# A change to a kernel

A Trainium2 kernel in raw Bass. Each change is traced through the code before it is run; then its result is given, and at the end why.

## The inputs

The reference program's inputs, by name, type and shape:

~~~text
x: float32 [32, 64, 256]
ctx_2048: float32 [32, 64, 256]
mask_1xSxS2_ff0: float32 [1, 64, 64]
L0_attn_Wq: float32 [256, 256]
L0_attn_Wk: float32 [256, 128]
L0_attn_Wv: float32 [256, 128]
L0_attn_Wo: float32 [256, 256]
L0_attn_lam_q1: float32 [8]
L0_attn_lam_k1: float32 [8]
L0_attn_lam_q2: float32 [8]
L0_attn_lam_k2: float32 [8]
L0_attn_g: float32 [16]
L0_xattn_W: float32 [64, 64]
L0_ffn_select_weight: float32 [8, 256, 8]
L0_ffn_select_mean_diff: float32 [8, 256]
L0_ffn_imp_center: float32 [8]
L0_ffn_imp_slope: float32 [8]
L0_ffn_lora_update: float32 [8, 256, 8]
L0_ffn_lora_degen: float32 [8, 256, 8]
L0_ffn_bias_w: float32 [8, 256]
L0_ffn_debias_w: float32 [8, 256]
L1_attn_A_log: float32 [32]
L1_attn_D: float32 [32]
L1_attn_B_w: float32 [64, 256]
L1_attn_B_b: float32 [64]
L1_attn_C_w: float32 [64, 256]
L1_attn_C_b: float32 [64]
L1_attn_dt_w: float32 [32, 256]
L1_attn_dt_b: float32 [32]
L1_attn_out_w: float32 [256, 256]
L1_attn_out_b: float32 [256]
L1_xattn_Wq: float32 [256, 2048]
L1_xattn_bq: float32 [2048]
L1_xattn_Wk: float32 [256, 512]
L1_xattn_bk: float32 [512]
L1_xattn_Wv: float32 [256, 512]
L1_xattn_bv: float32 [512]
L1_xattn_Wo: float32 [2048, 256]
L1_xattn_qn_w: float32 [128]
L1_xattn_kn_w: float32 [128]
L1_ffn_Wg: float32 [8, 256, 256]
L1_ffn_Wu: float32 [8, 256, 256]
L1_ffn_Wd: float32 [8, 256, 256]
L1_ffn_Ga: float32 [2, 256, 64]
L1_ffn_Gb: float32 [2, 64, 256]
L1_ffn_Ua: float32 [2, 256, 64]
L1_ffn_Ub: float32 [2, 64, 256]
L1_ffn_Da: float32 [2, 256, 64]
L1_ffn_Db: float32 [2, 64, 256]
L1_ffn_Wr: float32 [256, 8]
L1_ffn_temperature: float32 [1]
~~~

## The kernel

This version passes the check below. Parts that the changes do not touch are left out, as marked.

~~~python
import math
from contextlib import ExitStack
import numpy as np
import concourse.bass as bass
from concourse import mybir
F32 = mybir.dt.float32
F32R = mybir.dt.float32r
BF16 = mybir.dt.bfloat16
ALU = mybir.AluOpType
ACT = mybir.ActivationFunctionType
AX = mybir.AxisListType
P = 128
BATCH, SEQ, E = 32, 64, 256
TILES = BATCH * SEQ // P
PAIRS = TILES // 2
KC = E // P
# ... lines 17 to 45 left out
        self.core = core
# ... lines 47 to 110 left out
def differential_attention(core):
    nc, dram, ps, ident = core.nc, core.dram, core.psum, core.ident
    with ExitStack() as scope:
# ... lines 114 to 141 left out
        loaded = sem("loaded")
# ... lines 143 to 152 left out
        LOADS = 9 * 16
        block = scope.enter_context(nc.Block())
        def pipeline(eng, turn):
            first, last = 1, TILES - 3
            for t in range(-3, first):
                turn(t, lambda k: 0 <= k < TILES)
            with eng.Fori(first, last) as t:
                turn(t, lambda k: True)
            for t in range(last, TILES + 1):
                turn(t, lambda k: 0 <= k < TILES)
        def started(t, first):
            return not isinstance(t, int) or t >= first
        @block.sync
        def _(sp):
            for out, src in ((w_qk[:], chunked(dram["da_w_qk"])), (w_v[:], chunked(dram["da_w_v"])), (rotary[:], dram["rotary"]),
# ... lines 168 to 170 left out
                sp.dma_start(out, src).then_inc(loaded, 16)
            sp.wait_ge(loaded, LOADS)
# ... lines 173 to 180 left out
            def turn(t, valid):
                if valid(t):
                    pool.wait_ge(v_kept, t + 1)
                    if started(t, 1):
                        pool.wait_ge(heads_psum, 2 * t)
                    if started(t, -1) and valid(t + 1):
                        pool.wait_ge(keys_ready, t + 2)
                    for half in range(2):
                        rows = slice(64 * half, 64 * half + 64)
                        done = nc.gpsimd.tensor_copy(values[rows, :, :, half * 17:half * 17 + D_DV],
                                                     kept[rows, t].rearrange("p b (h d) -> p b h d", d=D_DV))
                    done.then_inc(values_ready, 1)
                if valid(t + 2):
                    pool.wait_ge(rot_ready, t + 3)
                    if valid(t):
                        pool.wait_ge(values_ready, t + 1)
                    nc.gpsimd.tensor_tensor(
                        keys[:], rot[:, None, 2 * P:3 * P].to_broadcast([P, D_HEADS // 2, P]),
                        head_mask[:, :, None].to_broadcast([P, D_HEADS // 2, P]), ALU.mult).then_inc(keys_ready, 1)
# ... lines 200 to 248 left out
        def _(dve):
            ln.on_vector(dve)
            nc.vector.memset(rms_eps[:], RMS_EPS)
            dve.wait_ge(loaded, LOADS)
# ... lines 253 to 272 left out
            def turn(t, valid):
# ... lines 274 to 309 left out
                if valid(t):
                    dve.wait_ge(heads_rows, t + 1)
                    for r in range(2):
                        nc.vector.reciprocal(pair(inv[:, r]), sums[r]).then_inc(inv_ready, 1)
# ... lines 314 to 328 left out
        def _(pe):
            pe.wait_ge(loaded, LOADS)
# ... lines 331 to 427 left out
PARTS = 3
# ... lines 429 to 431 left out
RING = 3
V_COLS = 32
SELU_SCALE, SELU_ALPHA = 1.0507009873554805, 1.6732632423543772
def feature_attention(core):
    nc, dram, ps, ident = core.nc, core.dram, core.psum, core.ident
    with ExitStack() as scope:
# ... lines 438 to 461 left out
        loaded, padded, consts_set, cleared_values, scaled_rstd = (sem(n) for n in ("loaded", "padded", "consts_set", "cleared_values", "scaled_rstd"))
# ... lines 463 to 473 left out
        LOADS, STORES = 2 * PARTS * 16, 2 * PARTS * 16
        block = scope.enter_context(nc.Block())
        def pipeline(eng, turn):
            first, last = 1, TILES - RING
            exists = lambda k: 0 <= k < TILES
            for t in range(-RING, first):
                turn(t, lambda d: (t + d) % RING, lambda d: (t + d) // RING, exists)
            with eng.Fori(0, (last - first) // RING) as i:
                for r in range(RING):
                    turn(RING * i + (first + r), lambda d: (first + r + d) % RING, lambda d: i + (first + r + d) // RING, lambda k: True)
            for t in range(last, TILES + 1):
                turn(t, lambda d: (t + d) % RING, lambda d: (t + d) // RING, exists)
        assert (TILES - RING - 1) % RING == 0
        def started(t, first):
            return not isinstance(t, int) or t >= first
        @block.sync
        def _(sp):
            sp.dma_start(ident_bf[:], dram["ident_bf"]).then_inc(loaded, 16)
            sp.dma_start(w_out[:], dram["fa_w_out"]).then_inc(loaded, 16)
# ... lines 493 to 515 left out
            def turn(t, ring, rounds, valid):
                if valid(t + 3):
                    if started(t, 0):
                        sp.wait_ge(values_psum, t + 1)
                    load_context(t + 3, ring(3))
                if valid(t):
                    max_to_stack(t, ring(0), 1)
                if valid(t + 2):
                    load(t, ring(2), rounds(2))
                if valid(t + 3):
                    store(t, ring(3))
                if valid(t + 1):
                    max_to_stack(t + 1, ring(1), 0)
            pipeline(sp, turn)
        @block.vector
        def _(dve):
# ... lines 532 to 541 left out
            def divide(tile, b):
# ... lines 543 to 545 left out
                nc.vector.reciprocal(inv[:], view[:, :, C_HD]).then_inc(inv_ready, 1)
# ... lines 547 to 551 left out
            def turn(t, ring, rounds, valid):
                if valid(t + 3) and started(t, -2):
                    dve.wait_ge(split_done, t + 3)
                    ln.normalise(rows[:], t + 3).then_inc(rows_ready, 1)
                for b in range(2):
                    for g in range(4):
                        if valid(t + 1):
                            maximum(t + 1, b, 2 * g)
                            maximum(t + 1, b, 2 * g + 1)
                        if g == 1 and b == 0 and valid(t - 1):
                            divide(t - 1, 1)
                        if g == 1 and b == 1 and valid(t):
                            divide(t, 0)
                if valid(t - 1):
                    dve.wait_ge(x_ready, t)
                    nc.vector.bn_stats(core.row_stats[:, t - 1, :], core.x[:, t - 1, :]).then_inc(stats_done, 1)
# ... lines 568 to 570 left out
        def _(act):
# ... lines 572 to 578 left out
            def split_high(n, slot, round):
                act.wait_ge(rows_ready, n + 1)
                act.wait_ge(context_ready[slot], 16 * round + 16)
                if started(n, RING):
                    act.wait_ge(stored[slot], STORES * round)
                for kind, source in enumerate((rows[:], context[:, slot])):
                    nc.scalar.copy(parts[:, slot, kind, 0], source).then_inc(high_ready, 1)
# ... lines 586 to 600 left out
            def turn(t, ring, rounds, valid):
# ... lines 602 to 607 left out
                if valid(t + 3):
                    split_high(t + 3, ring(3), rounds(3))
# ... lines 610 to 641 left out
        def _(pool):
# ... lines 643 to 671 left out
            def turn(t, ring, rounds, valid):
                if valid(t + 3):
                    split(t + 3, ring(3))
                if valid(t + 1):
                    split_max(t + 1, 0)
                if valid(t - 1):
                    pool.wait_ge(selu_ready, t)
                    nc.gpsimd.tensor_tensor(selu[:], above[:], negative[:], ALU.add).then_inc(selu_sum, 1)
                    pool.wait_ge(selu_sum, t)
                    nc.gpsimd.tensor_tensor(core.x[:, t - 1, :], core.x[:, t - 1, :], selu[:], ALU.add).then_inc(x_ready, 1)
                if valid(t + 1):
                    split_max(t + 1, 1)
            pipeline(pool, turn)
        @block.tensor
        def _(pe):
            pe.wait_ge(loaded, 32)
            pe.wait_ge(padded, 2 * RING * 16)
            def score_for_max(tile, slot, round, b, h):
                if (b, h) == (0, 0):
                    pe.wait_ge(stacked[slot], LOADS * round + LOADS)
# ... lines 692 to 733 left out
            def turn(t, ring, rounds, valid):
                def heads(b, g):
                    if valid(t + 1):
                        score_for_max(t + 1, ring(1), rounds(1), b, 2 * g)
                        score_for_max(t + 1, ring(1), rounds(1), b, 2 * g + 1)
# ... lines 739 to 766 left out
                if valid(t):
                    mix(t, ring(0), 0, 1)
                heads(1, 1)
                if valid(t + 1):
                    if valid(t - 1):
                        pe.wait_ge(channels_read, t)
                    elif valid(t):
                        pe.wait_ge(max_rows_ready, 2 * t + 2)
                    turn_max(t + 1, 0)
                if valid(t):
                    turn_mixed(t, 0)
                heads(1, 2)
                if valid(t + 1):
                    pe.wait_ge(context_ready[ring(1)], 16 * rounds(1) + 16)
                    pe.wait_ge(max_rows_ready, 2 * t + 3)
                    for k in range(2):
                        done = nc.tensor.transpose(ps[:, 7, k * P:(k + 1) * P], context[:, ring(1), k * P:(k + 1) * P], ident[:])
                    done.then_inc(values_psum, 1)
                heads(1, 3)
                if valid(t):
                    mix(t, ring(0), 1, 0)
            pipeline(pe, turn)
F_N, F_S, F_H = 8, 8, 8
F_SEL, F_UPD = F_N * F_S, F_N * F_H
F_IN = F_SEL + F_N + F_UPD
F_MEAN, F_UPD_AT = F_SEL, F_SEL + F_N
F_ROWS = 96
EXP_LIMIT = 87.0
def selected_update(core):
    nc, dram, ps, ident = core.nc, core.dram, core.psum, core.ident
    with ExitStack() as scope:
        sb = lambda name, shape, dt=F32: scope.enter_context(nc.sbuf_tensor(f"ff_{name}", shape, dt))
        sem = lambda name: core.sem(f"ff_{name}")
        ln = RowNorm(core, "ff", scope)
        w_in = sb("w_in", [P, KC, F_IN])
        debias = sb("debias", [P, KC, F_N])
        w_back = sb("w_back", [P, E])
        center, slope, first = sb("center", [P, F_N]), sb("slope", [P, F_N]), sb("first", [P, F_N])
        ones = sb("ones", [P, P])
        shift_parts, shift = sb("shift_parts", [P, KC, F_IN]), sb("shift", [P, F_IN])
        xn, xT = sb("xn", [P, 2, E]), sb("xT", [P, 2, E])
        proj = sb("proj", [P, TILES, F_IN])
        squares = sb("squares", [P, TILES, F_SEL])
        raw, dist, gate, hot = (sb(name, [P, TILES, F_N]) for name in ("raw", "dist", "gate", "hot"))
        length, best, pick, keep, move = (sb(name, [P, TILES]) for name in ("length", "best", "pick", "keep", "move"))
        chosen = sb("chosen", [P, 2, F_ROWS])
        chosenT = sb("chosenT", [P, 2, P])
        moved = sb("moved", [P, 2, E])
        loaded, zeroed, shift_step, shift_psum, shift_ready = (sem(n) for n in ("loaded", "zeroed", "shift_step", "shift_psum", "shift_ready"))
        xn_ready, xT_psum, xT_ready, projected, proj_ready = (sem(n) for n in ("xn_ready", "xT_psum", "xT_ready", "projected", "proj_ready"))
        squares_ready, gate_step, z_ready, gate_exp, hot_ready, moves = (sem(n) for n in ("squares_ready", "gate_step", "z_ready", "gate_exp", "hot_ready", "moves"))
        chosen_ready, bias_ready, turned, chosenT_ready, moved_ready, back, x_ready, stats_done = (
            sem(n) for n in ("chosen_ready", "bias_ready", "turned", "chosenT_ready", "moved_ready", "back", "x_ready", "stats_done"))
        LOADS = 6 * 16
        by_update = lambda a, width: a.rearrange("p (n s) -> p n s", s=width)
        def pipeline(eng, turn, before):
            first, last = 2, TILES - before
# ... lines 824 to 834 stand in the diff
        block = scope.enter_context(nc.Block())
        @block.sync
        def _(sp):
            for out, src in ((w_in[:], chunked(dram["ff_w_in"])), (debias[:], chunked(dram["ff_debias"])), (w_back[0:F_ROWS], dram["ff_w_back"]),
                             (center[:], dram["ff_center"]), (slope[:], dram["ff_slope"]), (first[:], dram["ff_first"])):
                sp.dma_start(out, src).then_inc(loaded, 16)
            sp.wait_ge(loaded, LOADS)
        @block.gpsimd
        def _(pool):
            nc.gpsimd.memset(chosen[:], 0.0).then_inc(zeroed, 1)
            pool.wait_ge(zeroed, 1)
            pool.wait_ge(hot_ready, 1)
            def turn(t, place, valid):
                if valid(t + 2):
                    if started(t, 0):
                        pool.wait_ge(turned, t + 1)
                    nc.gpsimd.tensor_copy(chosen[:, place(2), F_UPD:F_UPD + F_N], hot[:, t + 2, :]).then_inc(bias_ready, 1)
            pipeline(pool, turn, 2)
        @block.scalar
        def _(act):
            act.preload_act_table_set(EXP_LN)
            ln.on_scalar(act)
            def project(t, place, valid):
                if valid(t + 1):
                    act.wait_ge(xT_psum, t + 2)
                    nc.scalar.copy(xT[:, place(1)], ps[:, place(1), 0:E]).then_inc(xT_ready, 1)
                if isinstance(t, int) and t == -1:
                    act.wait_ge(shift_psum, 1)
                    nc.scalar.copy(shift[:], ps[:, 7, 0:F_IN]).then_inc(shift_ready, 1)
            pipeline(act, project, 1)
            act.wait_ge(proj_ready, TILES)
            nc.scalar.activation(squares[:], proj[:, :, 0:F_SEL], ACT.Square).then_inc(squares_ready, 1)
            act.wait_ge(z_ready, 1)
            nc.scalar.activation(gate[:], raw[:], ACT.Exp).then_inc(gate_exp, 1)
            act.wait_ge(moves, 2)
            def turn(t, place, valid):
                if valid(t + 1):
                    act.wait_ge(turned, t + 2)
                    nc.scalar.copy(chosenT[0:F_ROWS, place(1)], ps[0:F_ROWS, place(1), 0:P]).then_inc(chosenT_ready, 1)
                    if started(t, 1):
                        act.wait_ge(x_ready, t)
                    nc.scalar.activation(moved[:, place(1)], core.x[:, t + 1, :], ACT.Identity, bias=move[:, bass.ts(t + 1, 1)],
                                         scale=keep[:, bass.ts(t + 1, 1)]).then_inc(moved_ready, 1)
            pipeline(act, turn, 1)
        @block.vector
        def _(dve):
            ln.on_vector(dve)
            nc.vector.memset(ones[:], 1.0).then_inc(shift_step, 1)
            dve.wait_ge(ln.ready, 1)
            def project(t, place, valid):
                if valid(t + 2):
                    if started(t, 0):
                        dve.wait_ge(xT_psum, t + 1)
                    ln.normalise(xn[:, place(2)], t + 2).then_inc(xn_ready, 1)
                if isinstance(t, int) and t == -1:
                    dve.wait_ge(loaded, LOADS)
# ... lines 891 to 912 left out
            nc.vector.reciprocal(dist[:], dist[:]).then_inc(gate_step, 1)
            dve.wait_ge(squares_ready, 1)
            nc.vector.tensor_reduce(raw[:], squares[:].rearrange("p t (n s) -> p t n s", s=F_S), AX.X, ALU.add).then_inc(gate_step, 1)
            dve.wait_ge(gate_step, 5)
            nc.vector.tensor_tensor(raw[:], raw[:], dist[:], ALU.mult).then_inc(gate_step, 1)
            dve.wait_ge(gate_step, 6)
            nc.vector.tensor_tensor(raw[:], every(center), raw[:], ALU.subtract).then_inc(gate_step, 1)
            dve.wait_ge(gate_step, 7)
            nc.vector.tensor_tensor(raw[:], raw[:], every(slope), ALU.mult).then_inc(gate_step, 1)
            dve.wait_ge(gate_step, 8)
            nc.vector.tensor_scalar(raw[:], raw[:], EXP_LIMIT, None, ALU.min).then_inc(z_ready, 1)
# ... lines 924 to 926 left out
            nc.vector.reciprocal(gate[:], gate[:]).then_inc(gate_step, 1)
# ... lines 928 to 933 left out
            nc.vector.tensor_tensor(gate[:], gate[:], every(first), ALU.mult).then_inc(gate_step, 1)
# ... lines 935 to 946 left out
            def turn(t, place, valid):
                if valid(t + 2):
                    if started(t, 0):
                        dve.wait_ge(turned, t + 1)
                    nc.vector.tensor_tensor(by_update(chosen[:, place(2), 0:F_UPD], F_H), by_update(proj[:, t + 2, F_UPD_AT:], F_H),
                                            hot[:, t + 2, :, None].to_broadcast([P, F_N, F_H]), ALU.mult).then_inc(chosen_ready, 1)
                if valid(t):
                    dve.wait_ge(back, t + 1)
                    dve.wait_ge(moved_ready, t + 1)
                    nc.vector.tensor_tensor(core.x[:, t, :], moved[:, place(0)], ps[:, 2 + place(0), 0:E], ALU.add).then_inc(x_ready, 1)
                    dve.wait_ge(x_ready, t + 1)
                    nc.vector.bn_stats(core.row_stats[:, t, :], core.x[:, t, :]).then_inc(stats_done, 1)
# ... lines 959 to 961 left out
        def _(pe):
            def project(t, place, valid):
# ... lines 964 to 968 left out
                if isinstance(t, int) and t == -1:
                    pe.wait_ge(loaded, LOADS)
# ... lines 971 to 983 left out
            def turn(t, place, valid):
                if valid(t + 1):
                    pe.wait_ge(chosen_ready, t + 2)
                    pe.wait_ge(bias_ready, t + 2)
                    nc.tensor.transpose(ps[0:F_ROWS, place(1), 0:P], chosen[:, place(1)], ident[:]).then_inc(turned, 1)
                if valid(t):
                    pe.wait_ge(chosenT_ready, t + 1)
                    if started(t, 2):
                        pe.wait_ge(x_ready, t - 1)
                    nc.tensor.matmul(ps[:, 2 + place(0), 0:E], chosenT[0:F_ROWS, place(0)], w_back[0:F_ROWS], start=True, stop=True).then_inc(back, 1)
# ... lines 994 to 997 left out
def state_space(core):
    nc, dram, ps, ident = core.nc, core.dram, core.psum, core.ident
    with ExitStack() as scope:
# ... lines 1001 to 1020 left out
        loaded = sem("loaded")
# ... lines 1022 to 1028 left out
        LOADS = 10 * 16
        by_head = lambda a: a.rearrange("p (h d) -> p h d", d=S_HD)
        per_head = lambda a: a[:, :, None].to_broadcast([P, S_HEADS, S_HD])
        def pipeline(eng, turn, before):
            first = 3
            rounds = (TILES - before - first) // 2
            exists = lambda k: 0 <= k < TILES
            for t in range(-before, first):
                turn(t, lambda d: (t + d) % 2, exists)
            with eng.Fori(0, rounds) as i:
                for r in range(2):
                    turn(2 * i + (first + r), lambda d: (first + r + d) % 2, lambda k: True)
            for t in range(first + 2 * rounds, TILES + 1):
                turn(t, lambda d: (t + d) % 2, exists)
        def started(t, first):
            return not isinstance(t, int) or t >= first
        block = scope.enter_context(nc.Block())
        @block.sync
        def _(sp):
            for out, src in ((w_bc[:], chunked(dram["ss_w_bc"])), (w_dt[:], chunked(dram["ss_w_dt"])), (w_out[:], chunked(dram["ss_w_out"])),
# ... lines 1049 to 1051 left out
                sp.dma_start(out, src).then_inc(loaded, 16)
            sp.wait_ge(loaded, LOADS)
        @block.gpsimd
        def _(pool):
            pool.wait_ge(loaded, LOADS)
# ... lines 1057 to 1061 left out
            def turn(t, place, valid):
                if valid(t + 2):
                    if started(t, 0):
                        pool.wait_ge(level_psum, t + 1)
                    nc.gpsimd.tensor_tensor(inputs[:, place(2)].rearrange("p m (h d) -> p m h d", d=S_HD),
                                            by_head(xn_kept[:, t + 2, :])[:, None].to_broadcast([P, LEVELS, S_HEADS, S_HD]),
                                            decay_dt[:, t + 2, :, :, None].to_broadcast([P, LEVELS, S_HEADS, S_HD]), ALU.mult).then_inc(inputs_ready, 1)
                if valid(t + 1):
                    if started(t, 1):
                        pool.wait_ge(y_psum, t)
                    nc.gpsimd.tensor_tensor(by_head(own_rows[:, place(1)]), by_head(xn_kept[:, t + 1, :]), per_head(own[:, t + 1, :]),
                                            ALU.mult).then_inc(own_ready, 1)
            pipeline(pool, turn, 2)
        @block.scalar
        def _(act):
            act.preload_act_table_set(EXP_LN)
            ln.on_scalar(act)
            act.wait_ge(loaded, LOADS)
# ... lines 1080 to 1101 left out
            def turn(t, place, valid):
                if valid(t):
                    act.wait_ge(y_psum, t + 1)
                    nc.scalar.copy(yT[:, place(0)], ps[:, 6, 0:E]).then_inc(yT_ready, 1)
            pipeline(act, turn, 2)
        @block.vector
        def _(dve):
            ln.on_vector(dve)
            dve.wait_ge(ln.ready, 1)
            def project(t, place, valid):
# ... lines 1112 to 1116 left out
                if isinstance(t, int) and t == 0:
                    dve.wait_ge(loaded, LOADS)
# ... lines 1119 to 1141 left out
            def turn(t, place, valid):
                if valid(t):
                    if started(t, 1):
                        dve.wait_ge(sums_ready, t)
                    dve.wait_ge(level_psum, t + 1)
                    nc.vector.tensor_tensor(outputs[:].rearrange("p m (h d) -> p m h d", d=S_HD),
                                            ps[:, 3 * place(0):3 * place(0) + 3, :].rearrange("p k (m h d) -> p (k m) h d", m=2, d=S_HD),
                                            decay[:, t, :, :, None].to_broadcast([P, LEVELS, S_HEADS, S_HD]), ALU.mult).then_inc(outputs_ready, 1)
                    dve.wait_ge(outputs_ready, t + 1)
                    nc.vector.tensor_tensor(sums[:, place(0)], outputs[:, 0:LEVELS // 2], outputs[:, LEVELS // 2:], ALU.add).then_inc(sums_ready, 1)
                if valid(t + 2):
                    nc.vector.tensor_tensor(level_scores[:, place(2)], pairs[:], scoresT[:, t + 2, None, :].to_broadcast([P, LEVELS, P]),
                                            ALU.mult).then_inc(level_ready, 1)
                if valid(t - 1):
                    dve.wait_ge(out_psum, t)
                    dve.wait_ge(biased, TILES)
                    nc.vector.tensor_tensor(core.x[:, t - 1, :], core.x[:, t - 1, :], ps[:, 7, 0:E],
                                            ALU.add).then_inc(x_ready, 1)
                    dve.wait_ge(x_ready, t)
                    nc.vector.bn_stats(core.row_stats[:, t - 1, :], core.x[:, t - 1, :]).then_inc(stats_done, 1)
# ... lines 1162 to 1164 left out
        def _(pe):
            def project(t, place, valid):
# ... lines 1167 to 1171 left out
                if isinstance(t, int) and t == -1:
                    pe.wait_ge(loaded, LOADS)
# ... lines 1174 to 1194 left out
            def turn(t, place, valid):
                if valid(t + 1):
                    pe.wait_ge(level_ready, t + 2)
                    pe.wait_ge(inputs_ready, t + 2)
                    if started(t, 1):
                        pe.wait_ge(outputs_ready, t)
                    for m in range(LEVELS):
                        done = nc.tensor.matmul(ps[:, 3 * place(1) + m // 2, (m % 2) * E:(m % 2 + 1) * E], level_scores[:, place(1), m],
                                                inputs[:, place(1), m], start=True, stop=True)
                    done.then_inc(level_psum, 1)
                if valid(t - 1):
                    pe.wait_ge(yT_ready, t)
                    if started(t, 2):
                        pe.wait_ge(x_ready, t - 1)
                    for c in range(KC):
                        done = nc.tensor.matmul(ps[:, 7, 0:E], yT[:, place(-1), c * P:(c + 1) * P], w_out[:, c],
                                                start=(c == 0), stop=(c == KC - 1))
                    done.then_inc(out_psum, 1)
                if valid(t):
                    pe.wait_ge(own_ready, t + 1)
                    pe.wait_ge(sums_ready, t + 1)
                    for c in range(KC):
                        columns = slice(c * P, (c + 1) * P)
                        y = ps[:, 6, columns]
                        nc.tensor.matmul(y, own_rows[:, place(0), columns], ident[:], start=True, stop=False)
                        for m in range(LEVELS // 2):
                            done = nc.tensor.matmul(y, sums[:, place(0), m, columns], ident[:], start=False, stop=(m == LEVELS // 2 - 1))
                    done.then_inc(y_psum, 1)
# ... lines 1223 to 1225 left out
Q_COLS, KV_COLS = G_HEADS * G_HD, G_KV * G_HD
# ... lines 1227 to 1231 left out
def grouped_attention(core):
    nc, dram, ps, ident = core.nc, core.dram, core.psum, core.ident
    with ExitStack() as scope:
# ... lines 1235 to 1237 left out
        raw = sb("raw", [P, KC * Q_COLS])
# ... lines 1239 to 1257 left out
        loaded, w_q_loaded, w_o_loaded, consts_set, zeroed = (sem(n) for n in ("loaded", "w_q_loaded", "w_o_loaded", "consts_set", "zeroed"))
# ... lines 1259 to 1269 left out
        LOADS = 9 * 16
        HALF = G_HEADS // 2
        block = scope.enter_context(nc.Block())
        def pipeline(eng, turn):
            first, last = 1, TILES - 2
            for t in range(-2, first):
                turn(t, lambda k: 0 <= k < TILES)
            with eng.Fori(first, last) as t:
                turn(t, lambda k: True)
            for t in range(last, TILES + 1):
                turn(t, lambda k: 0 <= k < TILES)
        def started(t, first):
            return not isinstance(t, int) or t >= first
        @block.sync
        def _(sp):
            ctx_rows = chunked(dram["ctxT"])
            for g in range(G_KV):
                columns = slice(g * G_CHUNK, (g + 1) * G_CHUNK)
                sp.dma_start(raw[:].rearrange("p (c q) -> p c q", c=KC)[:, :, columns], chunked(dram["ga_w_q"])[:, :, columns]).then_inc(w_q_loaded, 16)
            for out, src in ((bias_q[:], dram["ga_bias_q"].to_broadcast([P, Q_COLS])),
# ... lines 1290 to 1293 left out
                sp.dma_start(out, src).then_inc(loaded, 16)
            def turn(t, valid):
                if valid(t + 1):
                    if started(t, 0):
                        sp.wait_ge(k_psum, t + 1)
                    sp.dma_start(ctxT_k[:], ctx_rows[:, :, bass.ts(t + 1, P)]).then_inc(ctx_k_ready, 16)
                if valid(t):
                    if started(t, 1):
                        sp.wait_ge(v_psum, t)
                    sp.dma_start(ctxT_v[:], ctx_rows[:, :, bass.ts(t, P)]).then_inc(ctx_v_ready, 16)
                if isinstance(t, int) and t == -1:
                    sp.wait_ge(w_q_split, KC)
                    sp.dma_start(raw[:].rearrange("p (h e) -> p h e", e=E), chunked(dram["ga_w_o"])).then_inc(w_o_loaded, 16)
            pipeline(sp, turn)
            sp.wait_ge(ctx_v_ready, 16 * TILES)
            sp.wait_ge(loaded, LOADS)
        @block.gpsimd
        def _(pool):
            nc.gpsimd.memset(values[:], 0.0).then_inc(zeroed, 1)
            pool.wait_ge(zeroed, 1)
            def turn(t, valid):
                if valid(t + 1):
                    pool.wait_ge(k_ready, t + 2)
                    nc.gpsimd.tensor_tensor(k_squares[:], k_raw[:], k_raw[:], ALU.mult).then_inc(k_squared, 1)
                if valid(t + 1):
                    for half in range(2):
                        heads = slice(HALF * half, HALF * (half + 1))
                        columns = slice(HALF * G_HD * half, HALF * G_HD * (half + 1))
                        pool.wait_ge(q_invs, 2 * t + (half + 3))
                        nc.gpsimd.tensor_tensor(q_scaled[:, columns].rearrange("p (h d) -> p h d", d=G_HD), q[:, columns].rearrange("p (h d) -> p h d", d=G_HD),
                                                q_inv[:, heads, None].to_broadcast([P, HALF, G_HD]), ALU.mult).then_inc(q_scaled_ready, 1)
                if isinstance(t, int) and t == -1:
                    pool.wait_ge(w_o_highs, 1)
                    nc.gpsimd.tensor_tensor(w_o_low[:], raw[:].rearrange("p (h e) -> p h e", e=E), w_o_high[:].bitcast(F32), ALU.subtract).then_inc(w_o_split, 1)
            pipeline(pool, turn)
        @block.scalar
        def _(act):
            act.preload_act_table_set(EXP_LN)
            ln.on_scalar(act)
            act.wait_ge(loaded, LOADS)
# ... lines 1334 to 1395 left out
        def _(dve):
# ... lines 1397 to 1400 left out
            for c in range(KC):
                weights = raw[:, c * Q_COLS:(c + 1) * Q_COLS]
# ... lines 1403 to 1405 left out
            dve.wait_ge(loaded, LOADS)
# ... lines 1407 to 1427 left out
            def turn(t, valid):
# ... lines 1429 to 1448 left out
                if isinstance(t, int) and t == -1:
                    dve.wait_ge(w_o_loaded, 16)
                    nc.vector.tensor_copy(w_o_high[:], raw[:].rearrange("p (h e) -> p h e", e=E)).then_inc(w_o_highs, 1)
# ... lines 1452 to 1454 left out
                if valid(t):
# ... lines 1456 to 1458 left out
                    nc.vector.reciprocal(inv[:], total[:]).then_inc(inv_ready, 1)
# ... lines 1460 to 1484 left out
        def _(pe):
            pe.wait_ge(loaded, LOADS)
# ... lines 1487 to 1601 left out
M_EXPERTS, M_FF = 8, 256
M_RANK, M_LORA = 64, 2
# ... lines 1604 to 1607 left out
def mixture(core):
    nc, dram, ps, ident = core.nc, core.dram, core.psum, core.ident
    with ExitStack() as scope:
# ... lines 1611 to 1613 left out
        RAW, LAG, MATRICES = 4, 2, 3
        GATE, UP, DOWN = range(MATRICES)
        raw = sb("raw", [P, RAW, MATRICES, KC, M_FF])
        w_high, w_low = (sb(name, [P, M_EXPERTS, MATRICES, KC, M_FF], F32R) for name in ("w_high", "w_low"))
        w_route = sb("w_route", [P, KC, M_EXPERTS])
        temperature, first = sb("temperature", [P, 1]), sb("first", [P, M_EXPERTS])
# ... lines 1620 to 1625 left out
        with ExitStack() as early:
            lora_a, lora_b = (early.enter_context(nc.sbuf_tensor(f"mo_{name}", [M_RANK, MATRICES, M_LORA, M_FF], F32))
                              for name in ("lora_a", "lora_b"))
        mid_high, mid_low = sb("mid_high", [P, 4, FT, 2 * P], F32R), sb("mid_low", [P, 4, FT, 2 * P], F32R)
        loaded, folded_psum, folded, xn_ready, xT_psum, xT_ready, xT_highs, xT_lows, routed, logits_ready, route_step, inverted = (
            sem(n) for n in ("loaded", "folded_psum", "folded", "xn_ready", "xT_psum", "xT_ready", "xT_highs", "xT_lows", "routed",
                             "logits_ready", "route_step", "inverted"))
        raw_loaded, w_highs, w_lows = core.sems("mo_raw_loaded", RAW), sem("w_highs"), sem("w_lows")
        gate_arg, gate_exp, dists, near_exp, zone_exp, mix_ready = (
            sem(n) for n in ("gate_arg", "gate_exp", "dists", "near_exp", "zone_exp", "mix_ready"))
        wide_psum, silu_ready, mid_ready, mid_highs, mid_lows, down_psum, added, stored = (
            sem(n) for n in ("wide_psum", "silu_ready", "mid_ready", "mid_highs", "mid_lows", "down_psum", "added", "stored"))
        LOADS = 5 * 16
        MIDS = M_EXPERTS * FT
        ADDS = 2 * M_EXPERTS
        EXPERT_LOADS = 16 * MATRICES
        def turns(eng, turn):
            turn(0, lambda k: k >= 0)
            with eng.Fori(1, PAIRS) as i:
                turn(i, lambda k: True)
        block = scope.enter_context(nc.Block())
        @block.sync
        def _(sp):
            for out, src in ((w_route[:], chunked(dram["mo_w_route"])), (temperature[:], dram["mo_temperature"].to_broadcast([P, 1])),
                             (first[:], dram["ff_first"]), (lora_a[:], dram["mo_lora_a"]), (lora_b[:], dram["mo_lora_b"])):
                sp.dma_start(out, src).then_inc(loaded, 16)
            for e in range(M_EXPERTS):
                if e >= RAW:
                    sp.wait_ge(w_lows, MATRICES * (e - RAW + 1))
                for k, name in enumerate(("gate", "up", "down")):
                    sp.dma_start(raw[:, e % RAW, k], chunked(dram[f"mo_w_{name}"][e])).then_inc(raw_loaded[e % RAW], 16)
            for e in range(M_EXPERTS - RAW, M_EXPERTS):
                sp.wait_ge(raw_loaded[e % RAW], EXPERT_LOADS * (e // RAW + 1))
            sp.wait_ge(loaded, LOADS)
            rows = dram["out"].rearrange("(t p) e -> p t e", p=P)
            with sp.Fori(0, PAIRS) as i:
                sp.wait_ge(added, ADDS * i + ADDS)
                sp.dma_start(rows[:, bass.ts(i, 2), :], core.x[:, bass.ts(i, 2), :]).then_inc(stored, 16)
            sp.wait_ge(stored, 16 * PAIRS)
        @block.gpsimd
        def _(pool):
            with pool.Fori(0, TILES // QUAD) as i:
                for u in range(QUAD):
                    t = QUAD * i + u
                    pool.wait_ge(xT_highs, t + 1)
                    nc.gpsimd.tensor_tensor(xT_low[:, :, bass.ts(t, P)], xT[:, u].rearrange("p (c t) -> p c t", c=KC),
                                            xT_high[:, :, bass.ts(t, P)].bitcast(F32), ALU.subtract).then_inc(xT_lows, 1)
            for e in range(M_EXPERTS):
                for k in range(MATRICES):
                    pool.wait_ge(w_highs, MATRICES * e + (k + 1))
                    nc.gpsimd.tensor_tensor(w_low[:, e, k], raw[:, e % RAW, k], w_high[:, e, k].bitcast(F32), ALU.subtract).then_inc(w_lows, 1)
        @block.scalar
        def _(act):
            act.preload_act_table_set(EXP_LN)
            ln.on_scalar(act)
            with act.Fori(0, TILES // QUAD) as i:
                for u in range(QUAD):
                    act.wait_ge(xT_psum, QUAD * i + (u + 1))
                    nc.scalar.copy(xT[:, u], ps[:, u, 0:E]).then_inc(xT_ready, 1)
                act.wait_ge(routed, QUAD * i + QUAD)
                nc.scalar.copy(logits[:, bass.ts(i, QUAD), :], ps[:, QUAD, 0:QUAD * M_EXPERTS].rearrange("p (t e) -> p t e", t=QUAD)).then_inc(logits_ready, 1)
                act.wait_ge(xT_lows, QUAD * i + QUAD)
            def split_high(e):
                if e < M_LORA:
                    act.wait_ge(folded, MATRICES * (e + 1))
                else:
# ... lines 1692 to 1706 stand in the diff
                nc.scalar.copy(mid_high[:, j // FT % 4, j % FT], mid[:, j % 4]).then_inc(mid_highs, 1)
            def turn(i, later):
                for e in range(M_EXPERTS):
                    for f in range(FT):
                        j = FT * e + f
                        act.wait_ge(wide_psum, MIDS * i + (j + 1))
                        nc.scalar.activation(silu[:, j % 4], ps[:, j % 4, 0:2 * P], ACT.Silu).then_inc(silu_ready, 1)
                        if later(j - 1):
                            middle_high(i, j - 1)
                    if isinstance(i, int) and e + RAW < M_EXPERTS:
                        split_high(e + RAW)
            turns(act, turn)
            middle_high(PAIRS, -1)
        @block.vector
        def _(dve):
            ln.on_vector(dve)
            dve.wait_ge(ln.ready, 1)
            with dve.Fori(0, TILES // QUAD) as i:
                for u in range(QUAD):
                    ln.normalise(xn[:, u], QUAD * i + u).then_inc(xn_ready, 1)
                for u in range(QUAD):
                    t = QUAD * i + u
                    dve.wait_ge(xT_psum, t + 1)
                    dve.wait_ge(xT_ready, t + 1)
                    nc.vector.tensor_copy(xT_high[:, :, bass.ts(t, P)], ps[:, u, 0:E].rearrange("p (c t) -> p c t", c=KC)).then_inc(xT_highs, 1)
# ... lines 1732 to 1750 stand in the diff
            nc.vector.reciprocal(gate[:], gate[:]).then_inc(route_step, 1)
            dve.wait_ge(route_step, 3)
            nc.vector.tensor_scalar(dist[:], gate[:], ZONE_CENTER, None, ALU.subtract).then_inc(route_step, 1)
            dve.wait_ge(route_step, 4)
            nc.vector.scalar_tensor_tensor(dist[:], dist[:], -1.0, dist[:], ALU.mult, ALU.max).then_inc(dists, 1)
# ... lines 1756 to 1761 stand in the diff
            dve.wait_ge(route_step, 7)
            nc.vector.tensor_reduce(total[:], zone[:], AX.X, ALU.add).then_inc(route_step, 1)
            dve.wait_ge(route_step, 8)
            nc.vector.tensor_scalar(nobody[:], total[:], TINY, None, ALU.is_lt).then_inc(route_step, 1)
            dve.wait_ge(route_step, 9)
# ... lines 1767 to 1772 stand in the diff
            nc.vector.tensor_reduce(best[:], rank[:], AX.X, ALU.max).then_inc(route_step, 1)
            dve.wait_ge(route_step, 13)
            nc.vector.tensor_tensor(hot1[:], rank[:], across(best), ALU.is_equal).then_inc(route_step, 1)
            dve.wait_ge(route_step, 14)
# ... lines 1777 to 1782 stand in the diff
            nc.vector.tensor_tensor(rank[:], rank[:], every(first), ALU.mult).then_inc(route_step, 1)
            dve.wait_ge(route_step, 18)
            nc.vector.tensor_reduce(best[:], rank[:], AX.X, ALU.max).then_inc(route_step, 1)
            dve.wait_ge(route_step, 19)
# ... lines 1787 to 1792 stand in the diff
            nc.vector.tensor_reduce(best[:], near[:], AX.X, ALU.add).then_inc(route_step, 1)
            dve.wait_ge(route_step, 23)
# ... lines 1795 to 1800 stand in the diff
            nc.vector.tensor_tensor(near[:], near[:], across(best), ALU.mult).then_inc(route_step, 1)
            dve.wait_ge(route_step, 27)
            nc.vector.tensor_scalar(nobody[:], nobody[:], -1.0, 1.0, ALU.mult, ALU.add).then_inc(route_step, 1)
            dve.wait_ge(route_step, 28)
            nc.vector.tensor_tensor(zone[:], zone[:], across(nobody), ALU.mult).then_inc(route_step, 1)
            dve.wait_ge(route_step, 29)
            nc.vector.tensor_tensor(zone[:], zone[:], near[:], ALU.add).then_inc(route_step, 1)
            dve.wait_ge(route_step, 30)
            nc.vector.tensor_reduce(total[:], zone[:], AX.X, ALU.add).then_inc(route_step, 1)
            dve.wait_ge(route_step, 31)
            nc.vector.tensor_scalar(total[:], total[:], TINY, None, ALU.max).then_inc(route_step, 1)
            dve.wait_ge(route_step, 32)
            nc.vector.reciprocal(total[:], total[:]).then_inc(route_step, 1)
            dve.wait_ge(route_step, 33)
            nc.vector.tensor_tensor(zone[:], zone[:], across(total), ALU.mult).then_inc(mix_ready, 1)
            dve.wait_ge(mix_ready, 1)
            def middle(i, j):
                dve.wait_ge(silu_ready, MIDS * i + (j + 1))
                nc.vector.tensor_tensor(mid[:, j % 4], silu[:, j % 4], ps[:, j % 4, 2 * P:4 * P], ALU.mult).then_inc(mid_ready, 1)
            def middle_low(i, j):
                place = (slice(None), j // FT % 4, j % FT)
                dve.wait_ge(mid_highs, MIDS * i + (j + 1))
                nc.vector.tensor_tensor(mid_low[place], mid[:, j % 4], mid_high[place].bitcast(F32), ALU.subtract).then_inc(mid_lows, 1)
            def add(i, e, later):
                dve.wait_ge(down_psum, M_EXPERTS * i + (e + 1))
                e, i = e % M_EXPERTS, i + e // M_EXPERTS
                for u in range(2):
                    t = 2 * i + u
                    if later(e - 1):
                        dve.wait_ge(added, ADDS * i + (2 * e + u - 1))
                    nc.vector.scalar_tensor_tensor(core.x[:, t, :], ps[:, 4 + e % 4, u * E:(u + 1) * E], zone[:, t, e:e + 1],
                                                   core.x[:, t, :], ALU.mult, ALU.add).then_inc(added, 1)
            def turn(i, later):
                for e in range(M_EXPERTS):
                    if later(e - LAG - 1):
                        add(i, e - LAG - 1, later)
                    for f in range(FT):
                        j = FT * e + f
                        middle(i, j)
                        if later(j - 1):
                            middle_low(i, j - 1)
            turns(dve, turn)
            middle_low(PAIRS, -1)
            for e in range(-LAG - 1, 0):
                add(PAIRS, e, lambda k: True)
        @block.tensor
        def _(pe):
            with pe.Fori(0, TILES // QUAD) as i:
                for u in range(QUAD):
                    pe.wait_ge(xn_ready, QUAD * i + (u + 1))
                    for c in range(KC):
                        done = nc.tensor.transpose(ps[:, u, c * P:(c + 1) * P], xn[:, u, c * P:(c + 1) * P], ident[:])
                    done.then_inc(xT_psum, 1)
                pe.wait_ge(loaded, LOADS)
                for u in range(QUAD):
                    pe.wait_ge(xT_ready, QUAD * i + (u + 1))
                    for c in range(KC):
# ... lines 1858 to 1862 left out
            for e in range(M_LORA):
                for k in range(MATRICES):
                    j = MATRICES * e + k
                    if j >= 4:
                        pe.wait_ge(folded, j - 3)
# ... lines 1868 to 1870 left out
                    done.then_inc(folded_psum, 1)
            pe.wait_ge(xT_lows, TILES)
            pe.wait_ge(folded, M_LORA * MATRICES)
            def widen(i, e, later):
                if isinstance(i, int):
                    pe.wait_ge(w_lows, MATRICES * e + UP + 1)
# ... lines 1877 to 1886 left out
            def narrow(i, e, later):
                if isinstance(i, int) and i == 0:
                    pe.wait_ge(w_lows, MATRICES * (e + 1))
# ... lines 1890 to 1899 left out
            def turn(i, later):
                for e in range(M_EXPERTS):
                    widen(i, e, later)
                    if later(e - LAG):
                        narrow(i, e - LAG, later)
                if isinstance(i, int):
                    pe.wait_ge(w_lows, MATRICES * M_EXPERTS)
# ... lines 1907 to 1914 left out
        core = Core(nc, ctx, dram)
# ... lines 1916 to 1921 left out
        if stages is not None and 6 not in stages:
# ... lines 1923 to 2006 left out
~~~

## The check

Each version is built for the chip and then run in the instruction-level simulator with its race detector on. The run must end, and the outputs must be finite and agree with the reference within bounds. A version can fail by a data race, a semaphore race, a deadlock, NaN or inf, wrong values, a read of memory that it has not written, or a refusal by the build. The simulator fills memory that was never written with NaN and refuses most reads of bytes that still belong to an earlier tile.

## Change 1, to the kernel above

~~~diff
--- before.py
+++ after.py
@@ -824,11 +824,11 @@
             exists = lambda k: 0 <= k < TILES
             for t in range(-before, first):
                 turn(t, lambda d: (t + d) % 2, exists)
-            rounds = (last - first) // 2
+            rounds = (last - first) // 4
             with eng.Fori(0, rounds) as i:
-                for r in range(2):
-                    turn(2 * i + (first + r), lambda d: (first + r + d) % 2, lambda k: True)
-            for t in range(first + 2 * rounds, TILES):
+                for r in range(4):
+                    turn(4 * i + (first + r), lambda d: (first + r + d) % 2, lambda k: True)
+            for t in range(first + 4 * rounds, TILES):
                 turn(t, lambda d: (t + d) % 2, exists)
         def started(t, first):
             return not isinstance(t, int) or t >= first
@@ -1692,15 +1692,13 @@
                     act.wait_ge(raw_loaded[e % RAW], EXPERT_LOADS * (e // RAW + 1))
                 for k in range(MATRICES):
                     nc.scalar.copy(w_high[:, e, k], raw[:, e % RAW, k]).then_inc(w_highs, 1)
-            split_high(0)
             act.wait_ge(gate_arg, 1)
             nc.scalar.activation(gate[:], logits[:], ACT.Exp).then_inc(gate_exp, 1)
-            split_high(1)
             act.wait_ge(dists, 1)
             nc.scalar.activation(near[:], dist[:], ACT.Exp, scale=-1.0 / FALLBACK_WIDTH).then_inc(near_exp, 1)
             nc.scalar.activation(dist[:], dist[:], ACT.Exp, scale=-1.0 / ZONE_WIDTH).then_inc(zone_exp, 1)
             act.preload_act_table_set("silu_and_others")
-            for e in range(M_LORA, RAW):
+            for e in range(RAW):
                 split_high(e)
             def middle_high(i, j):
                 act.wait_ge(mid_ready, MIDS * i + (j + 1))
@@ -1732,19 +1730,19 @@
             dve.wait_ge(loaded, LOADS)
             nc.vector.reciprocal(temperature[:], temperature[:]).then_inc(inverted, 1)
             dve.wait_ge(inverted, 1)
-            for e in range(M_LORA):
+            def fold(j):
+                e, k = j // MATRICES, j % MATRICES
                 dve.wait_ge(raw_loaded[e], EXPERT_LOADS)
-                for k in range(MATRICES):
-                    j = MATRICES * e + k
-                    dve.wait_ge(folded_psum, j + 1)
-                    nc.vector.tensor_tensor(raw[:, e, k], raw[:, e, k], ps[:, 4 + j % 4, :].rearrange("p (c f) -> p c f", c=KC),
-                                            ALU.add).then_inc(folded, 1)
+                dve.wait_ge(folded_psum, j + 1)
+                nc.vector.tensor_tensor(raw[:, e, k], raw[:, e, k], ps[:, 4 + j % 4, :].rearrange("p (c f) -> p c f", c=KC),
+                                        ALU.add).then_inc(folded, 1)
             across = lambda a: a[:, :, None].to_broadcast([P, TILES, M_EXPERTS])
             every = lambda a: a[:, None, :].to_broadcast([P, TILES, M_EXPERTS])
             dve.wait_ge(logits_ready, TILES // QUAD)
             nc.vector.tensor_scalar(logits[:], logits[:], temperature[:], -1.0, ALU.mult, ALU.mult).then_inc(route_step, 1)
             dve.wait_ge(route_step, 1)
             nc.vector.tensor_scalar(logits[:], logits[:], EXP_LIMIT, None, ALU.min).then_inc(gate_arg, 1)
+            fold(0)
             dve.wait_ge(gate_exp, 1)
             nc.vector.tensor_scalar(gate[:], gate[:], 1.0, None, ALU.add).then_inc(route_step, 1)
             dve.wait_ge(route_step, 2)
@@ -1756,6 +1754,7 @@
             nc.vector.tensor_scalar(zone[:], gate[:], ZONE_LOW, None, ALU.is_ge).then_inc(route_step, 1)
             dve.wait_ge(route_step, 5)
             nc.vector.scalar_tensor_tensor(zone[:], gate[:], ZONE_HIGH, zone[:], ALU.is_le, ALU.mult).then_inc(route_step, 1)
+            fold(1)
             dve.wait_ge(route_step, 6)
             dve.wait_ge(zone_exp, 1)
             nc.vector.tensor_tensor(zone[:], zone[:], dist[:], ALU.mult).then_inc(route_step, 1)
@@ -1767,6 +1766,7 @@
             nc.vector.tensor_reduce(best[:], near[:], AX.X, ALU.max).then_inc(route_step, 1)
             dve.wait_ge(route_step, 10)
             nc.vector.tensor_tensor(rank[:], near[:], across(best), ALU.is_ge).then_inc(route_step, 1)
+            fold(2)
             dve.wait_ge(route_step, 11)
             nc.vector.tensor_tensor(rank[:], rank[:], every(first), ALU.mult).then_inc(route_step, 1)
             dve.wait_ge(route_step, 12)
@@ -1777,6 +1777,7 @@
             nc.vector.scalar_tensor_tensor(gate[:], hot1[:], -2.0, near[:], ALU.mult, ALU.add).then_inc(route_step, 1)
             dve.wait_ge(route_step, 15)
             nc.vector.tensor_reduce(best[:], gate[:], AX.X, ALU.max).then_inc(route_step, 1)
+            fold(3)
             dve.wait_ge(route_step, 16)
             nc.vector.tensor_tensor(rank[:], gate[:], across(best), ALU.is_ge).then_inc(route_step, 1)
             dve.wait_ge(route_step, 17)
@@ -1787,6 +1788,7 @@
             nc.vector.tensor_tensor(hot2[:], rank[:], across(best), ALU.is_equal).then_inc(route_step, 1)
             dve.wait_ge(route_step, 20)
             nc.vector.tensor_tensor(hot1[:], hot1[:], hot2[:], ALU.add).then_inc(route_step, 1)
+            fold(4)
             dve.wait_ge(route_step, 21)
             nc.vector.tensor_tensor(near[:], near[:], hot1[:], ALU.mult).then_inc(route_step, 1)
             dve.wait_ge(route_step, 22)
@@ -1795,6 +1797,7 @@
             nc.vector.tensor_scalar(best[:], best[:], TINY, None, ALU.max).then_inc(route_step, 1)
             dve.wait_ge(route_step, 24)
             nc.vector.reciprocal(best[:], best[:]).then_inc(route_step, 1)
+            fold(5)
             dve.wait_ge(route_step, 25)
             nc.vector.tensor_tensor(best[:], best[:], nobody[:], ALU.mult).then_inc(route_step, 1)
             dve.wait_ge(route_step, 26)
~~~

### Trace

1. Hunks in order.
- `selected_update.pipeline`: unroll 2 to 4; touches `rounds`, the turn index, `place`, and the tail range.
- `mixture` ScalarE: `split_high(0)` and `split_high(1)` move behind the three `Exp` and the table preload; touches `w_high`, `raw`, `folded`, `w_highs`.
- `mixture` VectorE: the fold loop becomes `fold(j)`; touches `raw[:, e, k]`, PSUM banks 4 to 7, `raw_loaded`, `folded_psum`, `folded`.
- Six hunks insert `fold(0)` to `fold(5)` into the `route_step` chain.

2. Does the new unroll cover each turn once? `TILES` = 32·64/128 = 16, `first` = 2.
- `before` = 2: `last` = 14, `rounds` = 12 // 4 = 3. Loop turns: i=0 gives 2 to 5, i=1 gives 6 to 9, i=2 gives 10 to 13. Tail `range(14, 16)`. The last loop turn touches tile 15, inside the range.
- `before` = 1: `last` = 15, `rounds` = 13 // 4 = 3. Loop 2 to 13, tail 14 and 15 under `exists`.
The old form gave 6 rounds of 2, also 2 to 13, so the turns are identical. Slot: t = 4i + 2 + r, so (t + d) % 2 = (2 + r + d) % 2, which is `(first + r + d) % 2`. For i=1, r=3, t=9, `place(1)` = 6 % 2 = 0 = 10 % 2. Wait values such as `t + 2` follow t unchanged. The `before` values of the calls in lines 959 to 997 are left out.

3. Fold indices: j=0,1,2 give e=0, k=0,1,2 and banks 4,5,6; j=3 gives e=1, k=0, bank 7; j=4 gives bank 4; j=5 gives bank 5. `folded` still reaches 6 = `M_LORA * MATRICES`, in the same order. Each fold waits `raw_loaded[e] >= 48` and `folded_psum >= j + 1`. Operands: one SBUF input, one PSUM input, SBUF output, legal on VectorE.

4. Does the reorder close a wait cycle? Dependencies in order:
- `logits_ready` reaches `TILES // QUAD` inside ScalarE's first `Fori`, which needs `routed` from TensorE's first loop and `xT_lows` from GpSimd's first loop. None needs `folded`.
- VectorE raises `gate_arg`, then `fold(0)` waits `folded_psum >= 1`. TensorE's fold matmuls j=0 to 3 have no printed wait on `folded`; `if j >= 4: pe.wait_ge(folded, j - 3)` needs `folded >= 1` for j=4 and `>= 2` for j=5. `fold(4)` and `fold(5)` come after `fold(0)` and `fold(1)`, so these resolve.
- ScalarE now runs `gate_arg` wait, `Exp`, `dists` wait, two `Exp` with no wait on `folded` ahead of them. Had `split_high(0)` stayed, its `act.wait_ge(folded, 3)` would have blocked `gate_exp` while `fold(1)` sat behind `gate_exp`; the diff removes exactly that call.
- `split_high(0)` waits `folded >= 3` and `split_high(1)` waits `folded >= 6`; all folds need only `gate_exp`, `zone_exp` and `route_step` counts, issued before.
- `raw_loaded[0]` and `[1]` reach 48 from the first two experts, issued without a `w_lows` wait since e < `RAW`.
Lines 1868 to 1870 are left out. The printed waits form no cycle.

5. Waits that leave with the moved blocks. ScalarE loses `folded >= 3` before the `dists` wait's predecessor and `folded >= 6` before the last two `Exp`; more exactly `folded >= 3` stood before the first `Exp` and `folded >= 6` after it. Those activations touch `logits`, `gate`, `dist`, `near`, covered by `gate_arg` and `dists`. VectorE's routing chain loses the earlier `folded_psum` and `raw_loaded` waits; it reads `logits`, `temperature`, `first`, covered by `logits_ready`, `inverted` and `loaded`, all still printed ahead of it.

6. Does `w_highs` keep its meaning? `for e in range(RAW)` issues e=0,1,2,3 with k=0,1,2 each, counts 1 to 12 in the order GpSimd expects with `w_highs >= MATRICES * e + (k + 1)`. GpSimd reads `raw[:, e % RAW, k]` after that copy, which itself follows `folded`. The copy now runs under `silu_and_others`; the Trainium skill, ScalarE: Activation LUTs, states that copy is present in every table set.

7. Same-engine neighbours of each fold. The Trainium skill, VectorE: DVE Perf Modes, warns that back-to-back VectorE instructions need a semaphore for a read after write. Each fold writes only `raw[:, e, k]`, a distinct slice per j, and reads a PSUM bank; its neighbours touch `logits`, `gate`, `dist`, `zone`, `near`, `rank`, `best`, `first`, `hot1`, `hot2` and `nobody`. No byte is shared. Every `route_step` wait (1, 5, 6, 11, 16, 21, 25) remains after its fold, and folds increment `folded`, so the counts stay exact.

8. PSUM banks. `logits` is copied from `ps[:, QUAD]`; `QUAD` is left out, and `xT[:, u]` from banks below it. If that bank is 4, can `fold(0)` read bank 4 together with ScalarE's copy? `dve.wait_ge(logits_ready, TILES // QUAD)` now precedes every fold, so the read comes after the last copy. TensorE's write of bank 4 for j=0 against that copy is decided in lines left out. Can TensorE overwrite bank 4 (j=4) before `fold(0)` reads it? `pe.wait_ge(folded, 1)` forbids it; bank 5 has `folded >= 2`. While TensorE writes bank 4 for j=4, VectorE may read banks 5, 6 or 7, different banks; `fold(4)` waits `folded_psum >= 5`. Later use of banks 4 to 7 by `narrow` sits behind `pe.wait_ge(folded, M_LORA * MATRICES)`.

9. Reload of `raw` slots 0 and 1. Expert 4 loads after `w_lows >= 3`, expert 5 after `w_lows >= 6`. `w_lows >= 3` needs `w_highs >= 3`, which needs `folded >= 3`. Could `raw_loaded[0]` move past 48 while a wait for 48 is still pending? `fold(2)` is the last waiter on slot 0 and precedes `folded = 3`; `fold(5)` is the last on slot 1 and precedes `folded = 6`. The repeated waits are therefore ordered before the next increments.

10. `mid_high` and `mid_low` are allocated after the `early` scope closes and may overlap `lora_a` and `lora_b`. TensorE's last read of those (j=5) now happens later, after `fold(1)`. The first `mid_high` write needs `mid_ready`, from `middle`, which VectorE issues after `fold(5)` has waited `folded_psum >= 6`. The reads finish first. No allocation grows.

11. Weighing. The unroll reproduces the same turns, the semaphore counts are unchanged, and no cycle or unordered access appears in the printed lines. The riskiest new access is `fold(5)` writing `raw[:, 1, 2]` late in the chain while ScalarE wants it; `act.wait_ge(folded, MATRICES * (e + 1))` with value 6 closes it. Residual risk lies in the unprinted TensorE lines around the folds. The version is expected to pass.

Verdict before the run: it passes the check (chance of passing: 88 in 100).

### Result

The version passed the check.

## Why change 1 passed

A near version failed with a data race:

~~~text
RaceCondition: Single-core race (core 0)
READ(mo_temperature) without proper synchronization with prior op WRITE(mo_temperature) which is DVE instruction #1398, but this READ is only synchronized with DVE instructions through #1397.
Prior Instruction I-7778 : DVE Reciprocal wait:S[mo_loaded]>=80 out=[dt.float32@mo_temperature_set:[[1, 128], [1, 1]]] in=[dt.float32@mo_temperature_set:[[1, 128], [1, 1]]]  update:S[mo_inverted]++1
[cut]
~~~

From that version to this one:

~~~diff
--- before.py
+++ after.py
@@ -1728,7 +1728,4 @@
                     dve.wait_ge(xT_ready, t + 1)
                     nc.vector.tensor_copy(xT_high[:, :, bass.ts(t, P)], ps[:, u, 0:E].rearrange("p (c t) -> p c t", c=KC)).then_inc(xT_highs, 1)
-            dve.wait_ge(loaded, LOADS)
-            nc.vector.reciprocal(temperature[:], temperature[:]).then_inc(inverted, 1)
-            dve.wait_ge(inverted, 1)
             dve.wait_ge(loaded, LOADS)
             nc.vector.reciprocal(temperature[:], temperature[:]).then_inc(inverted, 1)
~~~

The exposed spot is `temperature`. The change removes the six folds that stood between `nc.vector.reciprocal(temperature[:], temperature[:]).then_inc(inverted, 1)` and `tensor_scalar(logits[:], logits[:], temperature[:], ...)`, so the read is now the next VectorE instruction. `dve.wait_ge(inverted, 1)` orders it. The `logits_ready` wait depends only on VectorE work issued before the reciprocal.

The near version issued the reciprocal block twice. The first reciprocal already met `inverted >= 1`, so nothing waited for the second. The message names that write: I-7778, `wait:S[mo_loaded]>=80` (5·16), DVE #1398, with the read synchronized only through #1397. The reader is cut off; it is likely the `tensor_scalar`. Two reciprocals would also undo the inversion; the message reports only the race, not the values.

The rule comes from the message: a VectorE read of what VectorE wrote needs synchronization through that write, here a wait that the earlier increments alone cannot meet. The Trainium skill, "VectorE: DVE Perf Modes", reports a stale per-partition scalar on trn2 without a semaphore, measured after `tensor_reduce`. With one reciprocal, count 1 belongs to the only writer.

Elsewhere, both `split_high` calls moved behind the `Exp` activations, so `act.wait_ge(folded, ...)` cannot block `gate_exp` (the version with them left in place was not run). Loop turns remain 2 to 13. The pass is a simulator result only.

The trace in hindsight. The forecast was right. Steps 4 and 5 decided it: no wait cycle, and `inverted` still covering `temperature`. Step 7 never examined the reciprocal and its reader as new neighbours.

Step 4, "need only `gate_exp`, `zone_exp` and `route_step` counts", is false: each fold also waits `raw_loaded[e] >= 48` and `folded_psum >= j + 1`.

Step 7, "(1, 5, 6, 11, 16, 21, 25) remains after its fold", is false: waits 1 and 5 precede `fold(0)` and `fold(1)`. The folds are followed by `gate_exp` 1, then `route_step` 6, 11, 16, 21, 25.

Steps 2, 4 and 8 rested on left-out lines (`before`, the fold matmuls, `QUAD`, `narrow`); the pass settles those doubts for the simulator.

To carry over. When a block moves out from between two VectorE instructions, check the pair that becomes adjacent. The read needs a wait whose value cannot be reached before the last writer has finished, or an explicit drain.
